# A change to a kernel

A Trainium2 kernel in raw Bass. Each change is traced through the code before it is run; then its result is given, and at the end why.

## The inputs

The reference program's inputs, by name, type and shape:

~~~text
L0_attn_hidden_states: float32 [2, 1024, 256]
L0_attn_Wqkv_w: float32 [4096, 256]
L0_attn_Wqkv_b: float32 [4096]
L0_attn_lambda_q1: float32 [128]
L0_attn_lambda_k1: float32 [128]
L0_attn_lambda_q2: float32 [128]
L0_attn_lambda_k2: float32 [128]
L0_attn_subln_w: float32 [256]
L0_attn_out_w: float32 [256, 2048]
L0_attn_out_b: float32 [256]
L0_ffn_W1: float32 [1024, 256]
L0_ffn_W2: float32 [256, 1024]
L0_ffn_W3: float32 [1024, 256]
L1_attn_Wq: float32 [256, 256]
L1_attn_bq: float32 [256]
L1_attn_Wk: float32 [256, 256]
L1_attn_bk: float32 [256]
L1_attn_Wv: float32 [256, 256]
L1_attn_bv: float32 [256]
L1_attn_Wo: float32 [256, 256]
L1_attn_bo: float32 [256]
L1_ffn_w12: float32 [8, 256, 256]
L1_ffn_w3: float32 [8, 256, 128]
L1_ffn_router_w: float32 [8, 256]
L1_ffn_expert_bias: float32 [8]
L1_ffn_sw1: float32 [1024, 256]
L1_ffn_sw2: float32 [1024, 256]
L1_ffn_sw3: float32 [256, 1024]
~~~

## The kernel

This version passes the check below. Parts that the changes do not touch are left out, as marked.

~~~python
from contextlib import ExitStack
import numpy as np
import concourse.bass as bass
from concourse import mybir
F32 = mybir.dt.float32
F32R = mybir.dt.float32r
BF16 = mybir.dt.bfloat16
ACT = mybir.ActivationFunctionType
ALU = mybir.AluOpType
AX = mybir.AxisListType
P = 128
B, T, HID = 2, 1024, 256
NT = T // P
KC = HID // P
HALF = 512
# ... lines 16 to 19 left out
E0 = 2 * D0
# ... lines 21 to 23 left out
UNITS0 = 12
# ... lines 25 to 30 left out
MAX_ROW = 32
SCALE1 = float(D1 ** -0.5)
CH_F0, CH_SHARED, CH_ROUTED = 8, 8, 8
EXPERTS = 8
CHUNKS = CH_F0 + CH_SHARED + CH_ROUTED
# ... lines 36 to 40 left out
def program(nc, d, ctx):
    def sem(name):
        return ctx.enter_context(nc.semaphore(name))
    def sb(name, shape, dt=F32, scope=ctx):
        return scope.enter_context(nc.sbuf_tensor(name, shape, dt))
    ps = [ctx.enter_context(nc.psum_tensor(f"ps{i}", [P, 2 * HALF], F32)) for i in range(4)]
    ring = [ps[0][:, 0:HALF], ps[0][:, HALF:], ps[1][:, 0:HALF], ps[1][:, HALF:]]
    xt_bank = [ps[2][:, 0:HALF], ps[2][:, HALF:], ps[3][:, 0:HALF], ps[3][:, HALF:]]
    X = sb("X", [P, NT, HID])
    XT_h = sb("XT_h", [P, KC, T], F32R)
    XT_l = sb("XT_l", [P, KC, T], F32R)
    ident = sb("ident", [P, P])
    ident_bf = sb("ident_bf", [P, P], BF16)
    mask_bf = sb("mask_bf", [P, P], BF16)
    rows_bc = sb("rows_bc", [P, 3, HID])
    subln = sb("subln", [P, KC])
    eps_col = sb("eps_col", [P, 1])
    bsel = sb("bsel", [P, 2])
    isum = sb("isum", [P, 32])
    rbias = sb("rbias", [P, EXPERTS])
    first = sb("first", [P, EXPERTS])
# ... lines 62 to 68 left out
    mv = sb("mv", [P, NT, 2])
    sd = sb("sd", [P, NT])
    rstd = sb("rstd", [P, NT])
    with ExitStack() as s:
        mask_raw = sb("mask_raw", [P, P], F32, s)
        lam_in = sb("lam_in", [P, 4, D0], F32, s)
        lam_prod = sb("lam_prod", [P, 2, D0], F32, s)
        lam_sum = sb("lam_sum", [P, 2], F32, s)
        lam_exp = sb("lam_exp", [P, 2], F32, s)
        hada_raw = sb("hada_raw", [P, P], F32, s)
        hada = sb("hada", [P, P], F32R, s)
        w2a = sb("w2a", [P, CH_F0, HID], F32, s)
        w2b = sb("w2b", [P, CH_F0, HID], F32, s)
        w2_h = sb("w2_h", [P, CH_F0, HID], F32R, s)
        w2_l = sb("w2_l", [P, CH_F0, HID], F32R, s)
    with ExitStack() as s:
        O = sb("O", [P, NT, HEADS0, E0], F32, s)
# ... lines 86 to 97 stand in the diff
            PT_l = sb("PT_l", [P, T], F32R, s2)
            sq_junk = ps[3][:, HALF:HALF + E0]
            nmax = sb("nmax", [P, 4, 2], F32, s2)
            lsum = sb("lsum", [P, 4, 2], F32, s2)
            rsum = sb("rsum", [P, 8, 2], F32, s2)
            mixc = sb("mixc", [P, 4], F32, s2)
        with ExitStack() as s2:
            Wo_raw = sb("Wo_raw", [P, 2 * HEADS0, HID], F32, s2)
            Wo_h = sb("Wo_h", [P, 2 * HEADS0, HID], F32R, s2)
            Wo_l = sb("Wo_l", [P, 2 * HEADS0, HID], F32R, s2)
            On = sb("On", [P, HEADS0, E0], F32, s2)
            OT_h = [sb(f"OT_h{i}", [P, 2 * HEADS0, P], F32R, s2) for i in range(2)]
            OT_l = [sb(f"OT_l{i}", [P, 2 * HEADS0, P], F32R, s2) for i in range(2)]
# ... lines 111 to 120 left out
    with ExitStack() as s:
# ... lines 122 to 133 left out
        tb = sb("tb", [P, NT, EXPERTS], F32, s)
        comb_oh = sb("comb_oh", [P, 2, NT, EXPERTS], F32, s)
# ... lines 136 to 141 stand in the diff
        V1 = sb("V1", [P, NT, HID], F32, s)
        Vs = sb("Vs", [P, NT, 4, 32], F32, s)
# ... lines 144 to 153 left out
        rsum1 = sb("rsum1", [P, NT], F32, s)
        OTs = sb("OTs", [P, T], F32, s)
# ... lines 156 to 161 stand in the diff
    wo_in = sem("wo_in")
    w2_out = sem("w2_out")
# ... lines 164 to 169 left out
    pre_dve = sem("pre_dve")
    pre_act = sem("pre_act")
    pre_pe = sem("pre_pe")
    pre_hi = sem("pre_hi")
    w2_ready = sem("w2_ready")
    z_done = sem("z_done")
    ln_st = sem("ln_st")
    ln_ag = sem("ln_ag")
    ln_sd = sem("ln_sd")
    ln_rs = sem("ln_rs")
    ln_done = sem("ln_done")
    xt_ps = sem("xt_ps")
    xt_hi = sem("xt_hi")
    xt_lo = sem("xt_lo")
    xb_done = sem("xb_done")
# ... lines 185 to 189 left out
    pj_dve = sem("pj_dve")
# ... lines 191 to 211 left out
    ot_ps = sem("ot_ps")
    ot_hi = sem("ot_hi")
# ... lines 214 to 219 stand in the diff
    up_mm = sem("up_mm")
    silu_done = sem("silu_done")
    gu_used = sem("gu_used")
# ... lines 223 to 225 left out
    down_mm = sem("down_mm")
# ... lines 227 to 232 left out
    rt_dve = sem("rt_dve")
    ct_ps = sem("ct_ps")
# ... lines 235 to 269 left out
    y1_mm = sem("y1_mm")
# ... lines 271 to 274 left out
    def tile(i, n=P):
        return slice(i * n, (i + 1) * n)
# ... lines 277 to 310 left out
        half = 0 if k < 4 else HALF
        return kb, max(half, kb * P), half + HALF
# ... lines 313 to 326 stand in the diff
            sp.dma_start(bva[:], d["bva"][g].partition_broadcast(P)).then_inc(wa_in, 16)
        def load_wb(g):
# ... lines 329 to 332 left out
        def load_chunk(b, c, j, down):
            cc = b * CHUNKS + c
# ... lines 335 to 347 stand in the diff
                sp.wait_ge(pj_dve, it * UNITS_IT + UNITS_IT)
                load_wa(g + 1)
# ... lines 350 to 352 left out
            with sp.Fori(0, CH_F0 // QUAD) as q:
                sp.wait_ge(z_done, LN_B * b + NT)
# ... lines 355 to 358 left out
            sp.wait_ge(z_done, LN_B * b + 2 * NT)
            load_bb(0)
            with sp.Fori(0, GROUPS1 - 1) as g:
# ... lines 362 to 364 left out
                sp.wait_ge(uk_full, 4 * it + 4)
                sp.wait_ge(uq_full, 4 * it + 4)
# ... lines 367 to 372 stand in the diff
                    sp.dma_start(d["combs"], combT[:]).then_inc(combt_out, 16)
                    sp.wait_ge(combt_out, 16 * b + 16)
                    for e in range(EXPERTS):
                        src = d["combs"].rearrange("(t e) p -> e t p", e=EXPERTS)[e]
                        sp.dma_start(comb_bc[:, e], src.partition_broadcast(P)).then_inc(comb_in, 16)
# ... lines 378 to 382 left out
            sp.wait_ge(ln_done, LN_B * b + LN_B)
            sp.dma_start(d["out"][b].rearrange("(t p) n -> p t n", p=P), X[:]).then_inc(out_done, 16)
        sp.wait_ge(out_done, 16 * B + 1)
    @block.tensor
    def _(pe):
# ... lines 388 to 400 stand in the diff
        def project0(it, u):
            if u == 0:
                pe.wait_ge(wa_lo, it + 1)
            if u < UNITS0:
# ... lines 405 to 407 left out
                for c in range(KC):
                    mm = pass3(pe, ring[u % 4], Wa_h[:, c, w], Wa_l[:, c, w], XT_h[:, c, n], XT_l[:, c, n],
                               c == 0, c == KC - 1)
            else:
                t, w = u - UNITS0, slice(UNITS0 // 2 * P, PROJ0)
# ... lines 413 to 418 left out
        def attn0_group(b, g, last):
            it = b * GROUPS0 + g
            def scores(n):
                h, i = n // NT, n % NT
                if n == 0:
                    pe.wait_ge(pj_dve, UNITS_IT * it + UNITS0)
# ... lines 425 to 471 left out
        def attn0_out(b):
            for i in range(NT + 1):
                if i < NT:
                    pe.wait_ge(on_done, NT * b + i + 1)
                    for q in range(4):
                        if i >= 1:
                            pe.wait_ge(ot_lo, 4 * NT * b + 4 * (i - 1) + q + 1)
# ... lines 479 to 482 left out
                if i >= 1:
                    t = i - 1
                    pe.wait_ge(ot_lo, 4 * NT * b + 4 * t + 4)
                    if t == 0:
                        pe.wait_ge(wo_lo, 4 * b + 4)
                    if t >= 2:
                        pe.wait_ge(z_done, LN_B * b + t - 1)
# ... lines 490 to 493 left out
                    mm.then_inc(y_mm, 1)
        def gate_up(b, c, j):
            cc = b * CHUNKS + c
            pe.wait_ge(fw_lo, cc + 3)
            for h in range(2):
                pe.wait_ge(gu_used, 2 * cc + h + 1)
                for k, ready in ((0, gate_mm), (1, up_mm)):
                    for kc in range(KC):
                        w, n = tile(k * KC + kc), tile(h, HALF)
                        mm = pass3(pe, ps[2 + h][:, tile(k, HALF)], Fw_h[j][:, w], Fw_l[j][:, w],
                                   XT_h[:, kc, n], XT_l[:, kc, n], kc == 0, kc == KC - 1)
                    mm.then_inc(ready, 1)
        def down(b, c, j):
            cc = b * CHUNKS + c
            w = slice(2 * KC * P, FFN_COLS)
            for t in range(NT):
                if t % 4 == 0:
# ... lines 511 to 516 stand in the diff
                for j in range(QUAD):
                    c = q * QUAD + (c0 + j)
                    if not (last and j == QUAD - 1):
                        gate_up(b, c + 1, (j + 1) % QUAD)
                    if j == 0:
                        pe.wait_ge(y_zero, 2 * b + layer + 1)
# ... lines 523 to 528 stand in the diff
            wait_xt(b, 2)
            for t in range(NT):
                if t >= 4:
                    pe.wait_ge(v1_done, NT * b + t - 3)
                for c in range(KC):
                    mm = pass3(pe, ring[t % 4][:, 0:HID], XT_h[:, c, tile(t)], XT_l[:, c, tile(t)], Wv_h[:, 0, c, :],
                               Wv_l[:, 0, c, :], c == 0, c == KC - 1)
                mm.then_inc(v1_mm, 1)
        def stack1(kind, p, h, it, heads_out):
# ... lines 538 to 546 left out
            bank = ps[3][:, HALF:] if kind == "uk" else ps[3][:, 0:HALF]
# ... lines 548 to 550 left out
        def score_piece(H, j, k):
# ... lines 552 to 556 left out
            bank = ps[0][:, tile(k % 2, HALF)]
# ... lines 558 to 567 left out
        def attn1_group(b, g, last):
            it = b * GROUPS1 + g
            def score_piece_t(H, j, k):
# ... lines 571 to 574 left out
                bank, base = ps[1][:, tile(k % 2, HALF)], z - HALF
# ... lines 576 to 624 left out
        def attn1_out(b):
# ... lines 626 to 632 left out
            for t in range(NT):
                pe.wait_ge(o1t_lo, 4 * b + t // 2 + 1)
                for c in range(KC):
                    mm = pass3(pe, ring[t // 2][:, tile(t % 2, HID)], O1T_h[:, c, tile(t)], O1T_l[:, c, tile(t)],
                               Wv_h[:, 1, c, :], Wv_l[:, 1, c, :], c == 0, c == KC - 1)
                mm.then_inc(y1_mm, 1)
        def router(b):
            pe.wait_ge(rw_lo, b + 1)
            wait_xt(b, 3)
            for h in range(2):
                for c in range(KC):
                    n = tile(h, HALF)
                    mm = pass3(pe, ps[0][:, n], Rw_h[:, c, :], Rw_l[:, c, :], XT_h[:, c, n], XT_l[:, c, n],
                               c == 0, c == KC - 1)
                mm.then_inc(lg_mm, 1)
            for t in range(NT):
                if t % 4 == 0:
# ... lines 650 to 667 stand in the diff
                attn0_group(b, g, False)
            attn0_group(b, GROUPS0 - 1, True)
# ... lines 670 to 692 left out
    def _(act):
        def x_parts(b, k):
            for j in range(NT // 2):
                act.wait_ge(xt_ps, LN_B // 2 * b + 4 * k + j + 1)
# ... lines 697 to 704 stand in the diff
            nc.scalar.mul(ba[:, 2:6], ba[:, 2:6], SCALE0)
            nc.scalar.mul(Wa_raw[:, :, q], Wa_raw[:, :, q], SCALE0).then_inc(wa_scaled, 1)
            act.wait_ge(wa_scaled, it + 1)
            nc.scalar.copy(Wa_h[:], Wa_raw[:]).then_inc(wa_hi, 1)
        def take0(it, u):
            if u < UNITS0:
                act.wait_ge(pj_mm, UNITS_IT * it + u + 1)
                dst = K_h[:, u // 2, tile(u % 2, HALF)] if u < 4 else \
                    Q_h[:, (u - 4) // 4, (u - 4) // 2 % 2, tile(u % 2, HALF)]
                nc.scalar.activation(dst, ring[u % 4], ACT.Identity, bias=ba[:, u // 2:u // 2 + 1]).then_inc(pj_hi, 1)
        def attn0_group(b, g, last):
            it = b * GROUPS0 + g
            def high(n):
                w = (n % NT + 1) * P
                act.wait_ge(pt_ps, STEPS0 * it + n + 1)
                nc.scalar.copy(PT_h[:, 0:w], ps[2][:, 0:w]).then_inc(pt_hi, 1)
# ... lines 721 to 725 left out
            for s in range(STEPS0):
# ... lines 727 to 733 left out
                if s < V_STEPS:
                    for t in (2 * s, 2 * s + 1):
                        act.wait_ge(pj_dve, UNITS_IT * it + UNITS0 + t + 1)
                        nc.scalar.copy(V_h[:, t, :], O[:, t, bass.ds(g * 2 + 1, 1), :]).then_inc(v_hi, 1)
# ... lines 738 to 752 left out
        def attn0_out(b):
            act.wait_ge(or_dve, 2 * b + 1)
            nc.scalar.activation(ssq[:], orstd[:], ACT.Sqrt).then_inc(or_act, 1)
# ... lines 756 to 758 left out
            for i in range(NT):
                for q in range(4):
                    act.wait_ge(ot_ps, 4 * NT * b + 4 * i + q + 1)
                    nc.scalar.copy(OT_h[i % 2][:, tile(q, 4), :],
                                   ring[q].rearrange("p (c n) -> p c n", c=4)).then_inc(ot_hi, 1)
        def ffn_split(b, c, j):
            cc = b * CHUNKS + c
            act.wait_ge(fw_in[j % 2], b * (CHUNKS * 16) + (c + (2 - j % 2)) * 16)
            nc.scalar.copy(Fw_h[j][:], Fw_raw[j % 2][:]).then_inc(fw_hi, 1)
        def ffn(b, c0, chunks, routed_from):
            def body(q, last, routed=False):
                for j in range(QUAD):
# ... lines 771 to 775 left out
                    for h in range(2):
                        act.wait_ge(gate_mm, 2 * cc + h + 1)
                        act.wait_ge(gu_used, 2 * cc + h + 1)
                        nc.scalar.activation(silu_g[h][:], ps[2 + h][:, 0:HALF], ACT.Silu).then_inc(silu_done, 1)
                        if routed:
                            act.wait_ge(hm_done, 2 * (b * EXPERTS + (c - (CH_F0 + CH_SHARED))) + h + 1)
                        else:
                            act.wait_ge(gu_used, 2 * cc + h + 3)
# ... lines 784 to 795 left out
        def stack1(kind, p, h, it):
            done = 4 * it + 2 * p + h
            if kind == "uq":
# ... lines 799 to 801 left out
                nc.scalar.activation(st_q[:], ps[3][:, 0:HALF], ACT.Identity, bias=bb[:, p:p + 1]).then_inc(uq_full, 1)
                act.wait_ge(uq_full, done + 1)
                nc.scalar.mul(neg_q[:], st_q[:], bsel[:, 0:1]).then_inc(uq_neg, 1)
            elif kind == "zk":
                act.wait_ge(uk_full, done + 1)
                nc.scalar.mul(neg_k[:], st_k[:], bsel[:, 1:2]).then_inc(uk_neg, 1)
        def max_rows(H, j, h):
            rows = slice(j % 2 * SLOT1 + MAX_ROW, j % 2 * SLOT1 + MAX_ROW + 2)
            act.wait_ge(nt_ps, 2 * H + h + 1)
            nc.scalar.copy(QS[rows, j, tile(h, HALF)], ps[3][rows, 0:HALF]).then_inc(n_done, 1)
        def attn1_group(b, g, last):
            it = b * GROUPS1 + g
            for j in range(4):
# ... lines 815 to 818 left out
                for kind, n in slot1(j, last):
                    if kind == "t":
# ... lines 821 to 824 left out
                        nc.scalar.activation(PT[:, n, a - (z - HALF):], ps[1][:, n % 2 * HALF + a - (z - HALF):(n % 2 + 1) * HALF],
                                             ACT.Exp, scale=SCALE1).then_inc(t_used, 1)
# ... lines 827 to 830 left out
                    elif kind == "c" and n == 0:
                        act.wait_ge(pv1_done, 3 * H + 1 + 3)
                        nc.scalar.copy(OTs[:, 0:HALF], ps[2][:, 0:HALF]).then_inc(ots_done[0], 1)
# ... lines 834 to 838 left out
        def router(b):
            act.wait_ge(rw_in, 16 * b + 16)
            nc.scalar.copy(Rw_h[:], Rw_raw[:]).then_inc(rw_hi, 1)
# ... lines 842 to 857 stand in the diff
            attn0_group(b, GROUPS0 - 1, True)
            attn0_out(b)
# ... lines 860 to 880 left out
    def _(dve):
        def x_parts(b, k):
            for j in range(NT // 2):
                dve.wait_ge(xt_hi, LN_B // 2 * b + 4 * k + j + 1)
                n = tile(j, 2 * P)
                nc.vector.tensor_tensor(XT_l[:, :, n], xt_bank[j].rearrange("p (c n) -> p c n", c=KC),
                                        XT_h[:, :, n].bitcast(F32), ALU.subtract).then_inc(xt_lo, 1)
        def residual(b, k, t, y):
            nc.vector.tensor_tensor(X[:, t, :], y, X[:, t, :], ALU.add).then_inc(z_done, 1)
# ... lines 890 to 906 stand in the diff
            at += (tile(u % 2, HALF),)
            dve.wait_ge(pj_hi, UNITS0 * it + u + 1)
            nc.vector.scalar_tensor_tensor(out=l[at], in0=ring[u % 4], scalar=ba[:, u // 2:u // 2 + 1],
                                           in1=h[at].bitcast(F32), op0=ALU.add,
                                           op1=ALU.subtract).then_inc(pj_dve, 1)
        def attn0_group(b, g, last):
            it = b * GROUPS0 + g
            def mix(n):
                dve.wait_ge(exp_done[1], STEPS0 * it + n + 1)
                nc.vector.reciprocal(rsum[:, n % 8, :], lsum[:, n % 4, :]).then_inc(rsum_ready, 1)
# ... lines 917 to 920 left out
            def low(n):
                w = (n % NT + 1) * P
                dve.wait_ge(pt_hi, STEPS0 * it + n + 1)
                nc.vector.tensor_tensor(PT_l[:, 0:w], ps[2][:, 0:w], PT_h[:, 0:w].bitcast(F32),
                                        ALU.subtract).then_inc(pt_lo, 1)
# ... lines 926 to 930 left out
            for s in range(STEPS0):
# ... lines 932 to 939 left out
                if s < V_STEPS:
                    for t in (2 * s, 2 * s + 1):
                        dve.wait_ge(pj_mm, UNITS_IT * it + UNITS0 + t + 1)
                        nc.vector.tensor_tensor(O[:, t, bass.ds(g * 2 + 1, 1), :],
                                                ring[t % 2 * 2 + 1][:, 0:E0].unsqueeze(1), bva[:].unsqueeze(1),
                                                ALU.add).then_inc(pj_dve, 1)
# ... lines 946 to 955 left out
        def attn0_out(b):
            dve.wait_ge(sq_done, STEPS0 * GROUPS0 * b + STEPS0 * GROUPS0 + 1)
            nc.vector.tensor_scalar(orstd[:], ssq[:], 1.0 / E0, EPS, ALU.mult, ALU.add).then_inc(or_dve, 1)
            dve.wait_ge(or_act, b + 1)
            nc.vector.reciprocal(orstd[:], ssq[:]).then_inc(or_dve, 1)
            dve.wait_ge(or_dve, 2 * b + 2)
            def normalise(i):
                if i >= 1:
                    dve.wait_ge(ot_ps, 4 * NT * b + 4 * i)
                for h in range(HEADS0):
                    ins = nc.vector.tensor_scalar(On[:, h, :], O[:, i, h, :], orstd[:, h * NT + i:h * NT + i + 1], None,
                                                  ALU.mult)
                ins.then_inc(on_done, 1)
            normalise(0)
            for q in range(4):
                dve.wait_ge(wo_hi, 4 * b + q + 1)
                n = tile(q, 4)
# ... lines 973 to 994 stand in the diff
                    dve.wait_ge(ct_copy, b + 1)
                for p in ps[0:2]:
                    last = nc.vector.memset(p[:], 0.0)
                last.then_inc(y_zero, 1)
            with dve.Fori(0, chunks // QUAD) as q:
                for j in range(QUAD):
                    c = q * QUAD + (c0 + j)
                    cc = b * CHUNKS + c
                    for h in range(2):
# ... lines 1004 to 1007 left out
                        nc.vector.tensor_tensor(Hf[j % 2][:, n], ps[2 + h][:, HALF:], silu_g[h][:],
                                                ALU.mult).then_inc(gu_used, 1)
                        if routed:
                            dve.wait_ge(gu_used, 2 * cc + h + 3)
                            dve.wait_ge(comb_in, EXPERTS * 16 * b + EXPERTS * 16)
                            nc.vector.tensor_tensor(Hf[j % 2][:, n], Hf[j % 2][:, n],
# ... lines 1014 to 1025 stand in the diff
                dve.wait_ge(bb_in, 32 * it + 32)
                dve.wait_ge(u_mm, 2 * done + 1)
                dve.wait_ge(ks_done, done + 1)
                nc.vector.scalar_tensor_tensor(out=st_k[:], in0=ps[3][:, HALF:], scalar=bb[:, 2 + p:3 + p],
                                               in1=alibi[:, p, n], op0=ALU.add, op1=ALU.add).then_inc(uk_full, 1)
            elif kind == "zq":
                dve.wait_ge(uq_neg, done + 1)
                for r in range(2):
                    rows = tile(r, SLOT1)
                    ins = nc.vector.tensor_tensor(QS[rows, 2 * p + r, n], st_q[rows, :], neg_q[rows, :].bitcast(F32), ALU.add)
                ins.then_inc(qs_done, 1)
        def row_max(H, k):
            i, a, z, _ = a_piece(k)
            dst = nmax1[:, i:i + 1] if i < 4 else nmax1_part[:, k % 2, i - 4:i - 3]
# ... lines 1040 to 1054 left out
            nc.vector.tensor_tensor(low, full, high.bitcast(F32), ALU.subtract).then_inc(nm_lo, 1)
        def attn1_group(b, g, last):
            it = b * GROUPS1 + g
            def output(H, j):
                o = ps[3][:, HALF:HALF + NT * 32].rearrange("p (t e) -> p t e", t=NT)
                dve.wait_ge(o_ps, H + 1)
                nc.vector.reciprocal(rsum1[:], o[:, :, D1]).then_inc(rs1_done, 1)
                dve.wait_ge(rs1_done, H + 1)
                nc.vector.tensor_tensor(O1[:, :, bass.ds(g * 4 * D1 + j * D1, D1)], o[:, :, 0:D1],
                                        rsum1[:].unsqueeze(2).to_broadcast([P, NT, D1]), ALU.mult).then_inc(o1_done, 1)
            for j in range(4):
                H = it * 4 + j
                for kind, n in slot1(j, last):
# ... lines 1068 to 1071 left out
                    elif kind == "c" and n == 1:
                        dve.wait_ge(pv1_done, 3 * H + 3 + 3)
                        nc.vector.tensor_copy(OTs[:, HALF:], ps[2][:, HALF:]).then_inc(ots_done[1], 1)
# ... lines 1075 to 1078 left out
        def attn1_out(b):
            for j in range(NT // 2):
                dve.wait_ge(o1t_hi, 4 * b + j + 1)
                n = tile(j, 2 * P)
# ... lines 1083 to 1094 stand in the diff
                nc.vector.tensor_copy(LG[:, tile(h, HALF)], ps[0][:, tile(h, HALF)]).then_inc(lg_copy, 1)
            dve.wait_ge(sig_exp, b + 1)
            done = [0]
            def then(ins):
                done[0] += 1
                ins.then_inc(rt_dve, 1)
                dve.wait_ge(rt_dve, R_B * b + done[0])
            def over_e(a):
                return a[:].unsqueeze(2).to_broadcast([P, NT, EXPERTS])
            def over_t(a):
                return a[:].unsqueeze(1).to_broadcast([P, NT, EXPERTS])
            def pick_first_best(vals, tmp, dst):
                then(nc.vector.tensor_reduce(tm[:], vals, AX.X, ALU.max))
# ... lines 1108 to 1110 left out
                then(nc.vector.tensor_tensor(dst, tmp, over_e(tm), ALU.is_equal))
            then(nc.vector.tensor_scalar(ta[:], ta[:], 1.0, None, ALU.add))
            then(nc.vector.reciprocal(sc[:], ta[:]))
            then(nc.vector.tensor_tensor(sel[:], sc[:], over_t(rbias), ALU.add))
            pick_first_best(sel[:], ta[:], oh)
            then(nc.vector.scalar_tensor_tensor(out=sel[:], in0=oh, scalar=-1e30, in1=sel[:], op0=ALU.mult,
                                                op1=ALU.add))
            pick_first_best(sel[:], ta[:], tb[:])
            then(nc.vector.tensor_tensor(oh, oh, tb[:], ALU.add))
            then(nc.vector.tensor_tensor(sc[:], sc[:], oh, ALU.mult))
            then(nc.vector.tensor_reduce(tm[:], sc[:], AX.X, ALU.add))
            then(nc.vector.tensor_scalar(tm[:], tm[:], 1e-9, None, ALU.add))
            then(nc.vector.reciprocal(tm[:], tm[:]))
            then(nc.vector.tensor_tensor(comb, sc[:], over_e(tm), ALU.mult))
# ... lines 1125 to 1150 stand in the diff
        dve.wait_ge(pre_dve, 14)
        with dve.Fori(0, B) as b:
            x_parts(b, 0)
            for u in range(UNITS0):
                take0(b * GROUPS0, u)
            with dve.Fori(0, GROUPS0 - 1) as g:
# ... lines 1157 to 1167 stand in the diff
            nc.vector.memset(nmax1_cols[:].bitcast(F32), 0.0).then_inc(qs_zero, 1)
            for t in range(NT):
                dve.wait_ge(v1_mm, NT * b + t + 1)
                nc.vector.tensor_tensor(V1[:, t, :], ring[t % 4][:, 0:HID], rows_bc[:, 2, :], ALU.add).then_inc(v1_done, 1)
            nc.vector.memset(ps[2][:, 0:HALF], 0.0).then_inc(o_zero, 1)
# ... lines 1173 to 1177 left out
                    row_max(b * HEADS1, n)
            with dve.Fori(0, GROUPS1 - 1) as g:
# ... lines 1180 to 1192 stand in the diff
            return nc.gpsimd.tensor_tensor(dst, full, high.bitcast(F32), ALU.subtract)
        def split_wa(it):
            pool.wait_ge(wa_hi, it + 1)
            low(Wa_l[:], Wa_raw[:], Wa_h[:]).then_inc(wa_lo, 1)
        def attn0_group(b, g):
            it = b * GROUPS0 + g
            for n in range(STEPS0):
                if n < V_STEPS:
                    for t in (2 * n, 2 * n + 1):
                        pool.wait_ge(v_hi, NT * it + t + 1)
                        low(V_l[:, t, :].unsqueeze(1), O[:, t, bass.ds(g * 2 + 1, 1), :],
                            V_h[:, t, :].unsqueeze(1)).then_inc(v_lo, 1)
# ... lines 1205 to 1209 left out
                                        ALU.mult).then_inc(mix_scaled, 1)
                pool.wait_ge(mix_scaled, STEPS0 * it + n + 1)
# ... lines 1212 to 1220 stand in the diff
            pool.nop(nofuse=True)
            for q in range(4):
                for c in range(KC):
                    w = Wo_raw[:, tile(q, 4), :].rearrange("p (h c) n -> p c h n", c=KC)[:, c]
                    nc.gpsimd.tensor_scalar(w, w, subln[:, c:c + 1], 1.0, ALU.mult, ALU.mult).then_inc(wo_scaled, 1)
        def ffn(b, c0, chunks):
            def split(c, j):
                pool.wait_ge(fw_hi, b * CHUNKS + c + 1)
                low(Fw_l[j][:], Fw_raw[j % 2][:], Fw_h[j][:]).then_inc(fw_lo, 1)
            def body(q, last):
                for j in range(QUAD):
# ... lines 1232 to 1234 left out
                    for h in range(2):
                        n = tile(h, HALF)
                        pool.wait_ge(h_hi, 2 * (b * CHUNKS + c) + h + 1)
# ... lines 1238 to 1243 left out
        def stack1(p, h, it):
            pool.wait_ge(uk_neg, 4 * it + 2 * p + h + 1)
            nc.gpsimd.tensor_tensor(KS[:, p, tile(h, HALF)], st_k[:], neg_k[:].bitcast(F32), ALU.add).then_inc(ks_done, 1)
# ... lines 1247 to 1261 left out
        pool.sem_inc(gu_used, 2)
        pool.sem_inc(down_mm, 2)
# ... lines 1264 to 1267 left out
            pool.sem_inc(free, 1)
        pool.sem_inc(out_done, 1)
# ... lines 1270 to 1276 stand in the diff
            ffn(b, 0, CH_F0)
            pool.wait_ge(wv_hi, b + 1)
# ... lines 1279 to 1285 left out
                head_values(j, j * D1)
            with pool.Fori(0, GROUPS1 - 1) as g:
# ... lines 1288 to 1294 stand in the diff
            ffn(b, CH_F0, CH_SHARED + CH_ROUTED)
def kernel(**inputs):
# ... lines 1297 to 1300 left out
    def rows(w):
        return w.T.reshape(-1, P, w.shape[0]).transpose(1, 0, 2)
    w, bias = a["L0_attn_Wqkv_w"], a["L0_attn_Wqkv_b"]
    nq, nk = 2 * HEADS0 * D0, 2 * GROUPS0 * D0
    wa, ba, bva = [], [], []
    for g in [*range(GROUPS0), 0]:
        k, v = slice(nq + g * E0, nq + (g + 1) * E0), slice(nq + nk + g * E0, nq + nk + (g + 1) * E0)
# ... lines 1308 to 1314 left out
    for g in range(GROUPS1):
        cols, bcols = np.zeros((HID, 4 * P), f32), np.zeros((4 * P,), f32)
        for s, (wn, bn) in enumerate((("L1_attn_Wq", "L1_attn_bq"), ("L1_attn_Wk", "L1_attn_bk"))):
            for j in range(4):
                src = slice((4 * g + j) * D1, (4 * g + j + 1) * D1)
# ... lines 1320 to 1327 left out
    bsel = np.zeros((P, 2), f32)
# ... lines 1329 to 1349 left out
    hada = np.ones((1, 1), f32)
    while hada.shape[0] < P:
        hada = np.block([[hada, hada], [hada, -hada]])
    arrays = {
# ... lines 1354 to 1362 left out
        "isum": np.tile(np.eye(32, dtype=f32), (4, 1)),
# ... lines 1364 to 1374 left out
    d["combs"] = nc.dram_tensor("combs", (NT * EXPERTS, P), F32, kind="Internal").ap()
# ... lines 1376 to 1378 left out
~~~

## The check

Each version is built for the chip and then run in the instruction-level simulator with its race detector on. The run must end, and the outputs must be finite and agree with the reference within bounds. A version can fail by a data race, a semaphore race, a deadlock, NaN or inf, wrong values, a read of memory that it has not written, or a refusal by the build. The simulator fills memory that was never written with NaN and refuses most reads of bytes that still belong to an earlier tile.

## Change 1, to the kernel above

~~~diff
--- before.py
+++ after.py
@@ -86,12 +86,12 @@
         ssq = sb("ssq", [P, HEADS0 * NT], F32, s)
         orstd = sb("orstd", [P, HEADS0 * NT], F32, s)
         with ExitStack() as s2:
-            V_h = sb("V_h", [P, NT, E0], F32R, s2)
-            V_l = sb("V_l", [P, NT, E0], F32R, s2)
             K_h = sb("K_h", [P, 2, T], F32R, s2)
             K_l = sb("K_l", [P, 2, T], F32R, s2)
             Q_h = sb("Q_h", [P, 2, 2, T], F32R, s2)
             Q_l = sb("Q_l", [P, 2, 2, T], F32R, s2)
+            V_h = sb("V_h", [P, NT, E0], F32R, s2)
+            V_l = sb("V_l", [P, NT, E0], F32R, s2)
             E1 = [sb(f"E1_{i}", [P, T], F32, s2) for i in range(2)]
             E2 = [sb(f"E2_{i}", [P, T], F32, s2) for i in range(2)]
             PT_h = sb("PT_h", [P, T], F32R, s2)
@@ -136,6 +136,7 @@
         comb, oh = comb_oh[:, 0], comb_oh[:, 1]
         tm = sb("tm", [P, NT], F32, s)
         combT = sb("combT", [NT * EXPERTS, P], F32, s)
+        Xn = sb("Xn", [P, NT, HID], F32, s)
     with ExitStack() as s:
         bb = sb("bb", [P, 4], F32, s)
         alibi = sb("alibi", [P, 2, T], F32, s)
@@ -156,6 +157,7 @@
         O1 = sb("O1", [P, NT, HID], F32, s)
         O1T_h, O1T_l = QS[:, 0:KC], QS[:, KC:2 * KC]
     const_in = sem("const_in")
+    w2_in = sem("w2_in")
     x_in = sem("x_in")
     out_done = sem("out_done")
     wa_in = sem("wa_in")
@@ -214,6 +216,7 @@
     ot_lo = sem("ot_lo")
     y_mm = sem("y_mm")
     y_zero = sem("y_zero")
+    y_bank = sem("y_bank")
     fw_hi = sem("fw_hi")
     fw_lo = sem("fw_lo")
     gate_mm = sem("gate_mm")
@@ -313,14 +316,10 @@
     LN_B = 4 * NT
     UNITS_IT = UNITS0 + NT
     R_B = 20
+    CONSTS = 9
     block = ctx.enter_context(nc.Block())
     @block.sync
     def _(sp):
-        for t, src in ((ident, "ident"), (mask_raw, "mask"), (hada_raw, "hada"), (bsel, "bsel"), (isum, "isum"),
-                       (subln, "subln"), (w2a, "w2")):
-            sp.dma_start(t[:], d[src]).then_inc(const_in, 16)
-        for t, src in ((rows_bc, "rows"), (lam_in, "lam"), (rbias, "rbias"), (first, "first")):
-            sp.dma_start(t[:], d[src].partition_broadcast(P)).then_inc(const_in, 16)
         def load_wa(g):
             sp.dma_start(Wa_raw[:], d["wa"][g]).then_inc(wa_in, 16)
             sp.dma_start(ba[:], d["ba"][g]).then_inc(wa_in, 16)
@@ -335,13 +334,21 @@
             sp.wait_ge(fw_lo, cc + 1)
             sp.dma_start(Fw_raw[j % 2][:, 0:2 * KC * P], d["fa"][c]).then_inc(fw_in[j % 2], 16)
             sp.dma_start(Fw_raw[j % 2][:, 2 * KC * P:], down).then_inc(fw_in[j % 2], 16)
+        def load_x(b):
+            sp.dma_start(Xn[:], d["x"][b].rearrange("(t p) n -> p t n", p=P)).then_inc(x_in, 16)
+        sp.dma_start(w2a[:], d["w2"]).then_inc(w2_in, 16)
+        sp.dma_start(hada_raw[:], d["hada"]).then_inc(w2_in, 16)
+        load_x(0)
+        for t, src in ((ident, "ident"), (mask_raw, "mask"), (bsel, "bsel"), (isum, "isum"),
+                       (subln, "subln")):
+            sp.dma_start(t[:], d[src]).then_inc(const_in, 16)
+        for t, src in ((rows_bc, "rows"), (lam_in, "lam"), (rbias, "rbias"), (first, "first")):
+            sp.dma_start(t[:], d[src].partition_broadcast(P)).then_inc(const_in, 16)
         load_wa(0)
         sp.wait_ge(w2_ready, 4)
         sp.dma_start(d["w2s"].rearrange("c p n -> p c n"), w2b[:]).then_inc(w2_out, 16)
         sp.wait_ge(w2_out, 16)
         with sp.Fori(0, B) as b:
-            sp.wait_ge(out_done, 16 * b + 1)
-            sp.dma_start(X[:], d["x"][b].rearrange("(t p) n -> p t n", p=P)).then_inc(x_in, 16)
             with sp.Fori(0, GROUPS0) as g:
                 it = b * GROUPS0 + g
                 sp.wait_ge(wa_lo, it + 1)
@@ -367,6 +374,7 @@
                 load_bb(g + 1)
             sp.wait_ge(z_done, LN_B * b + 3 * NT)
             sp.dma_start(Rw_raw[:], d["rw"]).then_inc(rw_in, 16)
+            load_x(B - 1)
             for c in range(CH_SHARED):
                 if c == QUAD:
                     sp.wait_ge(ct_copy, b + 1)
@@ -388,13 +396,15 @@
         def transpose_x(b, k):
             for j in range(NT // 2):
                 if k == 0:
+                    pe.wait_ge(const_in, CONSTS * 16)
                     pe.wait_ge(x_in, 16 * b + 16)
+                    pe.wait_ge(gu_used, 2 * CHUNKS * b + 2)
                 else:
                     pe.wait_ge(ln_done, LN_B * b + NT * (k - 1) + 2 * j + 2)
                 for c in range(KC):
                     for r in range(2):
                         mm = nc.tensor.transpose(xt_bank[j][:, c * 2 * P + r * P:c * 2 * P + (r + 1) * P],
-                                                 X[:, 2 * j + r, tile(c)], ident[:])
+                                                 (X if k else Xn)[:, 2 * j + r, tile(c)], ident[:])
                 mm.then_inc(xt_ps, 1)
         def wait_xt(b, k):
             pe.wait_ge(xt_lo, LN_B // 2 * b + 4 * k + 4)
@@ -511,6 +521,8 @@
                     pe.wait_ge(h_lo, 2 * cc + t // 4 + 5)
                 mm = pass3(pe, ring[t // 2][:, tile(t % 2, HID)], H_h[j % 2][:, tile(t)], H_l[j % 2][:, tile(t)],
                            Fw_h[j][:, w], Fw_l[j][:, w], False, True, skip_group_check=True)
+                if t in (1, 3, 5):
+                    mm.then_inc(y_bank, 1)
             mm.then_inc(down_mm, 1)
         def ffn(b, layer, c0, chunks):
             def body(q, last):
@@ -523,6 +535,10 @@
                     down(b, c, j)
             wait_xt(b, 2 * layer + 1)
             gate_up(b, c0, 0)
+            if layer == 1:
+                pe.wait_ge(rt_dve, R_B * b + R_B)
+                nc.tensor.transpose(ps[0][:, 0:P], comb_oh[:].rearrange("p a t e -> p (a t e)"),
+                                    ident[:]).then_inc(ct_ps, 1)
             quads(pe, chunks // QUAD, body)
         def attn1_values(b):
             pe.wait_ge(wv_lo, b + 1)
@@ -650,18 +666,16 @@
                     pe.wait_ge(lg_copy, 2 * b + t // 4 + 1)
                 mm = nc.tensor.transpose(ps[1][:, tile(t)], LG[:, tile(t)], ident[:])
             mm.then_inc(lg_t, 1)
-            pe.wait_ge(rt_dve, R_B * b + R_B)
-            nc.tensor.transpose(ps[0][:, 0:P], comb_oh[:].rearrange("p a t e -> p (a t e)"),
-                                ident[:]).then_inc(ct_ps, 1)
-        pe.wait_ge(pre_dve, 13)
+        pe.wait_ge(pre_dve, 8)
         for q in range(4):
             n = tile(q, 2)
             nc.tensor.matmul(ring[q], hada[:], w2_h[:, n, :], start=True, stop=False)
             nc.tensor.matmul(ring[q], hada[:], w2_l[:, n, :], start=False, stop=True).then_inc(pre_pe, 1)
-        pe.wait_ge(w2_ready, 4)
         with pe.Fori(0, B) as b:
             transpose_x(b, 0)
             wait_xt(b, 0)
+            pe.wait_ge(w2_ready, 4)
+            pe.wait_ge(pre_dve, 13)
             for u in range(UNITS0):
                 project0(b * GROUPS0, u)
             with pe.Fori(0, GROUPS0 - 1) as g:
@@ -697,8 +711,9 @@
                 nc.scalar.activation(XT_h[:, :, tile(j, 2 * P)], xt_bank[j].rearrange("p (c n) -> p c n", c=KC),
                                      ACT.Copy).then_inc(xt_hi, 1)
         def ln_sqrt(b, k):
-            act.wait_ge(ln_ag, LN_B * b + NT * k + NT)
-            nc.scalar.activation(sd[:], mv[:, :, 1], ACT.Sqrt, bias=eps_col[:]).then_inc(ln_sd, 1)
+            for h in range(2):
+                act.wait_ge(ln_ag, LN_B * b + NT * k + 4 * h + 4)
+                nc.scalar.activation(sd[:, tile(h, 4)], mv[:, tile(h, 4), 1], ACT.Sqrt, bias=eps_col[:]).then_inc(ln_sd, 1)
         def split_wa(it):
             act.wait_ge(wa_in, 48 * it + 48)
             q = slice(2 * D0, UNITS0 // 2 * D0)
@@ -842,16 +857,18 @@
             act.wait_ge(lg_t, b + 1)
             nc.scalar.activation(ta[:], ps[1][:].rearrange("p (t n) -> p t n", t=NT)[:, :, 0:EXPERTS], ACT.Exp,
                                  scale=-1.0).then_inc(sig_exp, 1)
-        act.wait_ge(pre_dve, 6)
-        nc.scalar.activation(lam_exp[:], lam_sum[:], ACT.Exp).then_inc(pre_act, 1)
         for q in range(4):
             act.wait_ge(pre_pe, q + 1)
             nc.scalar.mul(w2b[:, tile(q, 2), :], ring[q].rearrange("p (c n) -> p c n", c=2),
                           float((CH_F0 * P) ** -0.5)).then_inc(w2_ready, 1)
         split_wa(0)
+        act.wait_ge(pre_dve, 13)
+        nc.scalar.activation(lam_exp[:], lam_sum[:], ACT.Exp).then_inc(pre_act, 1)
         with act.Fori(0, B) as b:
             x_parts(b, 0)
             for u in range(UNITS0):
+                if u == UNITS0 - 1:
+                    act.wait_ge(xb_done, 2 * b + 1)
                 take0(b * GROUPS0, u)
             with act.Fori(0, GROUPS0 - 1) as g:
                 attn0_group(b, g, False)
@@ -890,17 +907,32 @@
         def stats(b, k, t):
             dve.wait_ge(z_done, LN_B * b + NT * k + t + 1)
             nc.vector.bn_stats(st[:, t, :], X[:, t, :]).then_inc(ln_st, 1)
-        def layernorm(b, k):
-            dve.wait_ge(ln_st, LN_B * b + NT * k + NT)
+        def moments(b, k, h):
+            dve.wait_ge(ln_st, LN_B * b + NT * k + 4 * h + 4)
             dve.nop(nofuse=True)
-            for t in range(NT):
+            for t in range(4 * h, 4 * h + 4):
                 nc.vector.bn_aggr(mv[:, t, :], st[:, t, :]).then_inc(ln_ag, 1)
-            dve.wait_ge(ln_sd, 4 * b + k + 1)
-            nc.vector.reciprocal(rstd[:], sd[:]).then_inc(ln_rs, 1)
-            dve.wait_ge(ln_rs, 4 * b + k + 1)
-            for t in range(NT):
+        def layernorm(b, k, h):
+            n = 8 * b + 2 * k + h + 1
+            dve.wait_ge(ln_sd, n)
+            nc.vector.reciprocal(rstd[:, tile(h, 4)], sd[:, tile(h, 4)]).then_inc(ln_rs, 1)
+            dve.wait_ge(ln_rs, n)
+            for t in range(4 * h, 4 * h + 4):
                 nc.vector.tensor_scalar(X[:, t, :], X[:, t, :], mv[:, t, 0:1], rstd[:, t:t + 1], ALU.subtract,
                                         ALU.mult).then_inc(ln_done, 1)
+        def add_norm(b, k, wait_tile, y):
+            for t in range(NT):
+                wait_tile(t)
+                residual(b, k, t, y(t))
+                if t >= 1:
+                    stats(b, k, t - 1)
+                if t == 4:
+                    moments(b, k, 0)
+                if t == 5:
+                    layernorm(b, k, 0)
+            stats(b, k, NT - 1)
+            moments(b, k, 1)
+            layernorm(b, k, 1)
         def take0(it, u):
             h, l = (K_h, K_l) if u < 4 else (Q_h, Q_l)
             at = (slice(None), u // 2) if u < 4 else (slice(None), (u - 4) // 4, (u - 4) // 2 % 2)
@@ -973,22 +1005,18 @@
                 nc.vector.tensor_tensor(Wo_l[:, n, :], Wo_raw[:, n, :], Wo_h[:, n, :].bitcast(F32),
                                         ALU.subtract).then_inc(wo_lo, 1)
             dve.wait_ge(xb_done, 2 * b + 1)
-            for i in range(NT + 1):
-                if i < NT:
-                    for q in range(4):
-                        dve.wait_ge(ot_hi, 4 * NT * b + 4 * i + q + 1)
-                        n = tile(q, 4)
-                        nc.vector.tensor_tensor(OT_l[i % 2][:, n, :], ring[q].rearrange("p (c n) -> p c n", c=4),
-                                                OT_h[i % 2][:, n, :].bitcast(F32), ALU.subtract).then_inc(ot_lo, 1)
-                if i + 1 < NT:
-                    normalise(i + 1)
-                if i >= 1:
-                    t = i - 1
-                    dve.wait_ge(y_mm, NT * b + t + 1)
-                    residual(b, 0, t, ps[3][:, t % 2 * HALF:t % 2 * HALF + HID])
-                    if t >= 1:
-                        stats(b, 0, t - 1)
-            stats(b, 0, NT - 1)
+            def next_tile(t):
+                for i in (0, 1) if t == 0 else (t + 1,):
+                    if i < NT:
+                        for q in range(4):
+                            dve.wait_ge(ot_hi, 4 * NT * b + 4 * i + q + 1)
+                            n = tile(q, 4)
+                            nc.vector.tensor_tensor(OT_l[i % 2][:, n, :], ring[q].rearrange("p (c n) -> p c n", c=4),
+                                                    OT_h[i % 2][:, n, :].bitcast(F32), ALU.subtract).then_inc(ot_lo, 1)
+                    if i + 1 < NT:
+                        normalise(i + 1)
+                dve.wait_ge(y_mm, NT * b + t + 1)
+            add_norm(b, 0, next_tile, lambda t: ps[3][:, t % 2 * HALF:t % 2 * HALF + HID])
         def ffn(b, layer, c0, chunks, routed):
             if not routed:
                 if layer == 1:
@@ -1014,12 +1042,12 @@
                                                     comb_bc[:, bass.ds(q * QUAD + j, 1), tile(h, 4)]
                                                     .rearrange("p e t n -> p (e t n)"), ALU.mult).then_inc(hm_done, 1)
         def ffn_out(b, k, c_end):
-            dve.wait_ge(down_mm, b * CHUNKS + c_end + 2)
-            for t in range(NT):
-                residual(b, k, t, ring[t // 2][:, tile(t % 2, HID)])
-                if t >= 1:
-                    stats(b, k, t - 1)
-            stats(b, k, NT - 1)
+            def bank(t):
+                if t < 6:
+                    dve.wait_ge(y_bank, 3 * CHUNKS * b + 3 * c_end - 2 + t // 2)
+                else:
+                    dve.wait_ge(down_mm, b * CHUNKS + c_end + 2)
+            add_norm(b, k, bank, lambda t: ring[t // 2][:, tile(t % 2, HID)])
         def stack1(kind, p, h, it):
             done, n = 4 * it + 2 * p + h, tile(h, HALF)
             if kind == "uk":
@@ -1083,12 +1111,8 @@
                 nc.vector.tensor_tensor(O1T_l[:, :, n], xt_bank[j].rearrange("p (c n) -> p c n", c=KC),
                                         O1T_h[:, :, n].bitcast(F32), ALU.subtract).then_inc(o1t_lo, 1)
             dve.wait_ge(xb_done, 2 * b + 2)
-            for t in range(NT):
-                dve.wait_ge(y1_mm, NT * b + t // 2 * 2 + 2)
-                residual(b, 2, t, ring[t // 2][:, tile(t % 2, HID)])
-                if t >= 1:
-                    stats(b, 2, t - 1)
-            stats(b, 2, NT - 1)
+            add_norm(b, 2, lambda t: dve.wait_ge(y1_mm, NT * b + t // 2 * 2 + 2),
+                     lambda t: ring[t // 2][:, tile(t % 2, HID)])
         def router(b):
             for h in range(2):
                 dve.wait_ge(lg_mm, 2 * b + h + 1)
@@ -1125,26 +1149,27 @@
             assert done[0] == R_B
             dve.wait_ge(ct_ps, b + 1)
             nc.vector.tensor_copy(combT[:], ps[0][0:NT * EXPERTS, 0:P]).then_inc(ct_copy, 1)
-        dve.wait_ge(const_in, 176)
+        dve.wait_ge(w2_in, 32)
+        src, dst = w2a, w2b
+        for n, h in enumerate((1, 2, 4)):
+            v, o = (a[:].rearrange("p (g r h) n -> p g r (h n)", r=2, h=h) for a in (src, dst))
+            nc.vector.tensor_tensor(o[:, :, 0], v[:, :, 0], v[:, :, 1], ALU.add).then_inc(pre_dve, 1)
+            nc.vector.tensor_tensor(o[:, :, 1], v[:, :, 0], v[:, :, 1], ALU.subtract).then_inc(pre_dve, 1)
+            dve.wait_ge(pre_dve, 2 + 2 * n)
+            src, dst = dst, src
+        nc.vector.tensor_copy(hada[:], hada_raw[:]).then_inc(pre_dve, 1)
+        nc.vector.tensor_copy(w2_h[:], src[:]).then_inc(pre_hi, 1)
+        dve.wait_ge(pre_hi, 1)
+        nc.vector.tensor_tensor(w2_l[:], src[:], w2_h[:].bitcast(F32), ALU.subtract).then_inc(pre_dve, 1)
+        dve.wait_ge(const_in, CONSTS * 16)
         nc.vector.memset(eps_col[:], EPS).then_inc(pre_dve, 1)
         nc.vector.tensor_copy(ident_bf[:], ident[:]).then_inc(pre_dve, 1)
         nc.vector.tensor_copy(mask_bf[:], mask_raw[:]).then_inc(pre_dve, 1)
-        nc.vector.tensor_copy(hada[:], hada_raw[:]).then_inc(pre_dve, 1)
         for k in range(2):
             nc.vector.tensor_tensor_reduce(out=lam_prod[:, k, :], in0=lam_in[:, 2 * k, :], in1=lam_in[:, 2 * k + 1, :],
                                            scale=1.0, scalar=0.0, op0=ALU.mult, op1=ALU.add,
                                            accum_out=lam_sum[:, k:k + 1]).then_inc(pre_dve, 1)
         nc.vector.tensor_scalar(subln[:], subln[:], 1.0 - LAMBDA_INIT, None, ALU.mult)
-        src, dst = w2a, w2b
-        for n, h in enumerate((1, 2, 4)):
-            v, o = (a[:].rearrange("p (g r h) n -> p g r (h n)", r=2, h=h) for a in (src, dst))
-            nc.vector.tensor_tensor(o[:, :, 0], v[:, :, 0], v[:, :, 1], ALU.add).then_inc(pre_dve, 1)
-            nc.vector.tensor_tensor(o[:, :, 1], v[:, :, 0], v[:, :, 1], ALU.subtract).then_inc(pre_dve, 1)
-            dve.wait_ge(pre_dve, 8 + 2 * n)
-            src, dst = dst, src
-        nc.vector.tensor_copy(w2_h[:], src[:]).then_inc(pre_hi, 1)
-        dve.wait_ge(pre_hi, 1)
-        nc.vector.tensor_tensor(w2_l[:], src[:], w2_h[:].bitcast(F32), ALU.subtract).then_inc(pre_dve, 1)
         dve.wait_ge(pre_act, 1)
         nc.vector.scalar_tensor_tensor(out=neglam[:], in0=lam_exp[:, 1:2], scalar=-LAMBDA_INIT, in1=lam_exp[:, 0:1],
                                        op0=ALU.add, op1=ALU.subtract).then_inc(pre_dve, 1)
@@ -1157,11 +1182,9 @@
                 attn0_group(b, g, False)
             attn0_group(b, GROUPS0 - 1, True)
             attn0_out(b)
-            layernorm(b, 0)
             x_parts(b, 1)
             ffn(b, 0, 0, CH_F0, False)
             ffn_out(b, 1, CH_F0)
-            layernorm(b, 1)
             x_parts(b, 2)
             nc.vector.memset(Vs[:], 1.0).then_inc(qs_zero, 1)
             nc.vector.memset(QS[:].bitcast(F32), 0.0).then_inc(qs_zero, 1)
@@ -1180,13 +1203,11 @@
                 attn1_group(b, g, False)
             attn1_group(b, GROUPS1 - 1, True)
             attn1_out(b)
-            layernorm(b, 2)
             x_parts(b, 3)
             router(b)
             ffn(b, 1, CH_F0, CH_SHARED, False)
             ffn(b, 1, CH_F0 + CH_SHARED, CH_ROUTED, True)
             ffn_out(b, 3, CHUNKS)
-            layernorm(b, 3)
     @block.gpsimd
     def _(pool):
         def low(dst, full, high):
@@ -1212,9 +1233,8 @@
                 nc.gpsimd.tensor_tensor(e1, e1, e2, ALU.add).then_inc(p_ready, 1)
                 if n == NT:
                     split_wa(it + 1)
-        def add_bias(b, k, row):
-            pool.wait_ge(xt_ps, LN_B // 2 * b + 4 * k + 4)
-            nc.gpsimd.tensor_tensor(X[:], X[:], rows_bc[:, row, :].unsqueeze(1).to_broadcast([P, NT, HID]),
+        def add_bias(src, row):
+            nc.gpsimd.tensor_tensor(X[:], src[:], rows_bc[:, row, :].unsqueeze(1).to_broadcast([P, NT, HID]),
                                     ALU.add).then_inc(xb_done, 1)
         def attn0_out(b):
             pool.wait_ge(wo_in, 64 * b + 64)
@@ -1270,7 +1290,11 @@
         pool.sem_inc(sq_done, 1)
         split_wa(0)
         with pool.Fori(0, B) as b:
-            add_bias(b, 0, 0)
+            pool.wait_ge(const_in, CONSTS * 16)
+            pool.wait_ge(x_in, 16 * b + 16)
+            pool.wait_ge(out_done, 16 * b + 1)
+            add_bias(Xn, 0)
+            pool.wait_ge(xb_done, 2 * b + 1)
             with pool.Fori(0, GROUPS0) as g:
                 attn0_group(b, g)
             attn0_out(b)
@@ -1288,7 +1312,8 @@
                 attn1_group(b, g)
             for h in range(2):
                 stack1(1, h, b * GROUPS1 + (GROUPS1 - 1))
-            add_bias(b, 2, 1)
+            pool.wait_ge(xt_ps, LN_B // 2 * b + 12)
+            add_bias(X, 1)
             pool.wait_ge(rw_in, 16 * b + 16)
             pool.wait_ge(rw_hi, b + 1)
             low(Rw_l[:], Rw_raw[:], Rw_h[:]).then_inc(rw_lo, 1)
~~~

### Trace

1. The hunks, in order.
   - The SBUF order of `V_h/V_l` and `K/Q` changes.
   - `Xn` (8 KiB per partition) joins the FFN scope.
   - `w2_in`, `y_bank` and `CONSTS = 9` are new.
   - SP issues w2a, hada, `load_x(0)`, nine constants and `load_wa(0)`, then the w2b store. The in-loop X load behind `out_done` goes, and `load_x(B - 1)` comes before the shared chunks.
   - PE: the k=0 transposes read `Xn` with new waits, `y_bank` increments appear in `down`, the combine transpose moves behind `gate_up`, and the preamble waits change.
   - ACT: the square root goes in halves, `lam_exp` moves later, and `xb_done` gates unit 11.
   - DVE: `add_norm` runs in halves, `ffn_out` goes by bank, and the preamble is reordered.
   - Pool: `add_bias(src, row)` reads `Xn` and waits on `x_in` and `out_done`.

2. Preamble counts. w2_in gets 2 DMAs, 32, which meets `wait_ge(w2_in, 32)`. const_in gets 5 + 4 = 9 DMAs, 144 = `CONSTS * 16`. pre_dve: the butterflies give 1 to 6 with waits at 2, 4 and 6; hada is 7, w2_l 8, eps/ident_bf/mask_bf 9 to 11, the lam products 12 and 13, neglam 14. PE waits 8, which covers hada and w2_l, and w2_h precedes w2_l through pre_hi. ACT waits 13 for `lam_sum`. All agree.

3. Can the preamble hang? ACT needs pre_pe, PE needs pre_dve 8, and DVE needs only w2_in for that and const_in for the counts up to 13. ACT then takes `split_wa(0)` (wa_in 48, issued before SP's w2_ready wait) and `lam_exp`, which frees DVE. No cycle.

4. `Xn` contents. Load 0 is issued at the start and load 1 after `z_done` 3*NT of b=0. The third, in b=1, refetches x[1], and nobody reads it. PE and Pool wait x_in 16 and 32, and each load is behind the last batch's readers through z_done. The values are right.

5. Does `Xn` share bytes with attention data at b=0? The exact address depends on hidden lines 111 to 133. The diff gates Q's last unit: ACT waits `xb_done` 2b+1 at u=11, DVE's Q_l write waits `pj_hi` 12, and V comes later in the new order. That fits an `Xn` over bytes written only after that gate; the address itself is not printed, so nothing is claimed against it.

6. X itself. Pool waits `out_done` 1, then 17 before writing X, so the output DMA of batch 0 has read it. DVE's residuals wait `xb_done` 2b+1. The second `add_bias` waits xt_ps 16b+12, the k=2 transposes. Ordered.

7. PE k=0 in batch 1 writes ps[2] and ps[3]. gu_used starts at 2 and gains 2 per chunk, 48 per batch, so the wait for 50 covers all reads of gate and up. Ring banks are reused only after xt_lo, which DVE gives after its `ffn_out` reads.

8. `add_norm` in attn0_out: at t=5 DVE waits ln_sd, which ACT gives after its 32 OT copies. Has DVE fed them? `next_tile(0)` does i=0 and 1, and `next_tile(5)` does i=6 and `normalise(7)`. So on_done is 8 and ot_lo 28, PE can transpose i=7, and ACT gets ot_ps 32. ln_sd targets are 8b+2k+h+1, two per k. k=1's transposes j=2 and 3 into ps[3] wait ln_done 6 and 8, after all residual reads. Closed.

9. `y_bank`: three increments per chunk, on t=1, 3, 5. The last chunk's bank 0 is 3*c_end-2, as waited; t=6 and 7 use down_mm c_end+2 with its initial 2. PE writes another bank meanwhile.

10. The combine transpose after `gate_up` of the first shared chunk needs rt_dve 20. gate_up's gu_used targets belong to finished chunks, and DVE waits only for ct_ps. ps[0] was released through lg_copy, and the memsets follow ct_copy. No hang.

11. Removed orderings. The old SP sequence was store w2b, `sp.wait_ge(w2_out, 16)`, then the X load inside the loop. PE waited x_in, so everything behind the first transposes also stood behind the end of the w2b store. Now `load_x(0)` is issued before it. Does anything still order w2b's DMA read before a reuse of its bytes?

12. Who reuses them? The preamble scope closes and the next line opens the one with `O`, so both start at one base. The preamble holds mask_raw 512 B, lam_in 2048 B, lam_prod 1024 B, two tiny tensors, hada_raw and hada 512 B each (with E0 = KC*P = 256, D0 = 128), so w2a starts near 4.5 KiB and w2b covers about 12.5 to 20.5 KiB. O is [NT, 8 heads, 256] fp32, 8 KiB per t (the 16 Wo blocks give 8 heads). For g=0, DVE writes `O[:, t, bass.ds(g * 2 + 1, 1), :]`, at 17 to 18 KiB for t=2. That lies inside w2b, with room for padding.

13. The path to that write at it=0: DVE waits pj_mm 15, and PE's units wait wa_lo 1, xt_lo, `w2_ready` 4 and pre_dve 13. w2_ready says ACT wrote w2b; it does not say that the store has read it. wa_in 48 comes from `load_wa(0)`, issued before the store. x_in 16 and const_in 144 also come from earlier DMAs. The next SP work, `load_wa(1)`, waits pj_dve 20, which is itself behind these O writes.

14. Might queue order help? "DMA: Bandwidth & Descriptors" in the Trainium skill says only the full completion semaphore shows that a DMA is done, and that completion is not FIFO per issuing engine. The only printed wait on w2_out is SP's, and no printed path carries it to DVE. Many matmuls stand between, so the store would usually have finished, but time is not an order. A wait in hidden lines 413 to 418 or 932 to 939 cannot be excluded; the old code had no need of one.

15. Weighing. Counts, hangs, banks and the moved transposes close. What stays open is the unordered pair: the DMA read of `w2b` into `w2s` against DVE's write of `O` at t=2 in the first group. It needs no unusual values, only a detector that follows semaphores. The forecast is a data race in SBUF, early in batch 0.

Verdict before the run: it fails with a data race (chance of passing: 27 in 100).

### Result

The version failed with a data race.

~~~text
RaceCondition: Single-core race (core 0)
WRITE(O) without proper synchronization with prior op READ(w2b) that updates w2_out to 16, but this WRITE only waited on w2_out >= 0. The prior op is SDMA packets on HWDGE queue of SP (qSPDynamicHW) engines 0,1,2,3,4,5,6,7,8,9,10,11,12,13,14,15 (#15 on engine 0).
Prior Instruction I-68 :  SP DMACopy wait:S[w2_ready]>=4 out=[dt.float32@w2s_set:[[256, 128], [32768, 8], [1, 256]]] in=[dt.float32@w2b_set:[[2048, 128], [256, 8], [1, 256]]] queue=qSPDynamicHW mode=Copy oob_is_err=True cce_op=AluOpType.bypass single_packet=False ant_dge_precooked=True  update:S[w2_out]+=16
Current Instruction I-7955 : DVE TensorTensor out=[dt.float32@O_set:R[DVE_tmp_7960][[16384, 128], [1, 256]]] in=[dt.float32@ps0_set+512:[[1024, 128], [1, 256]], dt.float32@bva_set:[[256, 128], [1, 256]]] op=AluOpType.add  update:S[pj_dve]++1
~~~

## Trying a fix

Steps 11 to 15 of the trace found this fault. I-68 is SP's store reading `w2b` into `w2s`, which raises `w2_out` to 16; I-7955 is DVE's `O` add that increments `pj_dve`, still at `w2_out` 0. DVE needs a wait for 16 before its first group.

~~~diff
--- before.py
+++ after.py
@@ -1179,4 +1179,5 @@
             for u in range(UNITS0):
                 take0(b * GROUPS0, u)
+            dve.wait_ge(w2_out, 16)
             with dve.Fori(0, GROUPS0 - 1) as g:
                 attn0_group(b, g, False)
~~~

The wait puts every DVE write to `O` behind the store's 16 increments. The store needs only `w2_ready` 4, which ACT gives without these writes, so no cycle forms; nothing else raises `w2_out`, so batch 1 passes the wait at once. The early `Xn` load and the first twelve units stay ahead of it. The chief risk is a second race that this one hid, most likely around the bytes of `Xn`, whose address is not printed. A pass is more likely than not. Chance of passing: 77 in 100.

The patched version passed the check.

The pass confirms that DVE's wait for 16 removes the reported race and that no second fault shows in this check; the patched version was not run on a chip. It cures the fault by a true completion wait. It stands ahead of the whole first group, so it gives up any overlap of the store with that group's DVE work before the first `O` write; directly before that write would also serve.

## Why change 1 failed

The rule, from "DMA: Bandwidth & Descriptors" in the Trainium skill: only the full completion count shows a DMA done. Before the change, `X` was loaded behind SP's wait for the store, and PE's `x_in` wait carried that order through `pj_mm` to DVE. On a chip nothing orders the pair either, and a late store would put attention values into `w2s`; the matmuls between make that unlikely (not run).

The trace in hindsight. Steps 11 to 13 decided it and hold. Recounted: pre_dve 14, const_in 144, gu_used 50, ot_lo 28, y_bank `3*c_end-2`, pj_mm 15 for t=2, pj_dve 20 and the byte ranges all agree. The message's `O` row of 16384 elements confirms 64 KiB, hence 8 heads.

The message settles step 14's doubt about hidden lines: DVE had waited on `w2_out` >= 0 only. Step 5's place for `Xn` was a guess from the diff; its address is not printed. The message says nothing on it, and the patched version's pass shows only that no race is reported there.

To carry over. When a DMA load is moved ahead of a wait on another DMA's completion, list every overwrite of the second DMA's source bytes, and every use of its destination bytes, that was ordered only through the load's semaphore, including those by tensors of a later scope at the same addresses.
